# A change to a kernel

A Trainium2 kernel in Tile for eight cores. Each change is traced through the code before it is run; then its result is given, and at the end why.

## The inputs

From the reference program:

~~~python
kernel_name = 'mk_xattn_ffn_d2_seqx_r4_33d37f'
~~~

The reference program's inputs, by name, type and shape, before any split over the cores:

~~~text
x: bfloat16 [8, 256, 256]
ctx_1024: bfloat16 [8, 256, 256]
L0_xattn_ln1_w: bfloat16 [256]
L0_xattn_ln1_b: bfloat16 [256]
L0_xattn_ln2_w: bfloat16 [256]
L0_xattn_ln2_b: bfloat16 [256]
L0_xattn_Wq: bfloat16 [256, 1024]
L0_xattn_Wkv: bfloat16 [256, 2048]
L0_xattn_Wo: bfloat16 [1024, 256]
L0_ffn_w_router: bfloat16 [16, 256]
L0_ffn_gate_up_proj: bfloat16 [16, 256, 1024]
L0_ffn_down_proj: bfloat16 [16, 512, 256]
L0_ffn_w_gate: bfloat16 [512, 256]
L0_ffn_w_up: bfloat16 [512, 256]
L0_ffn_w_down: bfloat16 [256, 512]
L1_xattn_Wq: bfloat16 [256, 256]
L1_xattn_bq: bfloat16 [256]
L1_xattn_Wk: bfloat16 [256, 256]
L1_xattn_bk: bfloat16 [256]
L1_xattn_Wv: bfloat16 [256, 256]
L1_xattn_bv: bfloat16 [256]
L1_xattn_Wo: bfloat16 [256, 256]
L1_xattn_bo: bfloat16 [256]
L1_ffn_gate_w: bfloat16 [8, 256]
L1_ffn_w_gate: bfloat16 [8, 1024, 256]
L1_ffn_w_up: bfloat16 [8, 1024, 256]
L1_ffn_w_down: bfloat16 [8, 256, 1024]
~~~

## The kernel

This version passes the check below.

~~~python
from concourse import mybir, bass
from concourse.kernels.custom_comms.mesh import tile_mesh_alltoall_device, tile_mesh_allgather_device
F32 = mybir.dt.float32
F16 = mybir.dt.float16
BF = mybir.dt.bfloat16
I32 = mybir.dt.int32
U32 = mybir.dt.uint32
A = mybir.AluOpType
AF = mybir.ActivationFunctionType
X = mybir.AxisListType.X
A8 = ("core_a", "core_b", "hbm")
G8 = [list(range(8))]
EPS = 1e-5
NE = 16
CAP = 56
NSLOT = 16 * CAP
def input_shard_spec():
    return {
        "x": (A8, None, None),
        "ctx_1024": (A8, None, None),
        "L1_ffn_w_gate": (A8, None, None),
        "L1_ffn_w_up": (A8, None, None),
        "L1_ffn_w_down": (A8, None, None),
    }
def kernel(tc, ins, outs):
    nc = tc.nc
    out = outs[0]
    V, S, P, T = nc.vector, nc.scalar, nc.gpsimd, nc.tensor
    with tc.sbuf_pool(name="sb", bufs=1) as sb, tc.psum_pool(name="ps", bufs=1) as pp:
        _body(tc, nc, V, S, P, T, sb, pp, ins, out)
def _body(tc, nc, V, S, P, T, sb, pp, ins, out):
    def big(dt=F32, name="big"):
        return pp.tile([128, 1024 if dt == F32 else 2048], dt, name=name, tag="big", bufs=3)
    def sm(dt=F32, name="sm"):
        return pp.tile([128, 512 if dt == F32 else 1024], dt, name=name, tag="sm", bufs=2)
    def t(shape, dt, name, tag=None, bufs=1):
        return sb.tile(shape, dt, name=name, tag=tag or name, bufs=bufs)
    def load(shape, src, name, eng=None, dt=BF):
        d = t(shape, dt, name)
        (eng or nc.sync).dma_start(out=d[:], in_=src)
        return d
    xin = load([128, 2, 256], ins["x"][0].rearrange("(h p) d -> p h d", p=128), "xin")
    cin = load([128, 2, 256], ins["ctx_1024"][0].rearrange("(h p) d -> p h d", p=128), "cin", nc.scalar)
    lnp = t([128, 4, 2], BF, "lnp")
    for i, n in ((0, "ln1_w"), (1, "ln1_b"), (2, "ln2_w"), (3, "ln2_b")):
        (nc.scalar if i < 2 else nc.sync).dma_start(out=lnp[:, i, :], in_=ins["L0_xattn_" + n].rearrange("(c p) -> p c", p=128))
    wq = load([128, 2, 1024], ins["L0_xattn_Wq"].rearrange("(c p) n -> p c n", p=128), "wq")
    wkv = t([128, 2, 2048], BF, "wkv")
    wkv_src = ins["L0_xattn_Wkv"].rearrange("(c p) n -> p c n", p=128)
    nc.sync.dma_start(out=wkv[:, :, 0:1024], in_=wkv_src[:, :, 0:1024])
    nc.sync.dma_start(out=wkv[:, :, 1024:2048], in_=wkv_src[:, :, 1024:2048])
    wo = load([128, 8, 256], ins["L0_xattn_Wo"].rearrange("(c p) n -> p c n", p=128), "wo")
    l1w = t([128, 4, 2, 256], BF, "l1w")
    for i, n in enumerate(["Wq", "Wk", "Wv", "Wo"]):
        nc.sync.dma_start(out=l1w[:, i], in_=ins["L1_xattn_" + n].rearrange("(c p) n -> p c n", p=128))
    wgn = t([64, 256], BF, "wgn")
    V.memset(wgn[:], 0.0)
    nc.sync.dma_start(out=wgn[0:16, :], in_=ins["L0_ffn_w_router"][:, :])
    nc.sync.dma_start(out=wgn[32:40, :], in_=ins["L1_ffn_gate_w"][:, :])
    brow = t([1, 2, 256], BF, "brow")
    for i, n in enumerate(["bv", "bo"]):
        nc.sync.dma_start(out=brow[:, i, :], in_=ins["L1_xattn_" + n].rearrange("(o n) -> o n", o=1))
    bcol = t([128, 2, 4], BF, "bcol")
    V.memset(bcol[:, 0, :], 0.0)
    V.memset(bcol[:, 1, :], 1.0)
    for i, n in enumerate(["bq", "bk"]):
        for j in range(4):
            nc.sync.dma_start(out=bcol[32 * j : 32 * j + 16, i, :], in_=ins["L1_xattn_" + n].rearrange("(c j i) -> j i c", c=4, j=4)[j])
    sgn = load([128, 4, 256], ins["L0_ffn_w_gate"].rearrange("(c p) n -> p c n", p=128), "sgn")
    sun = load([128, 4, 256], ins["L0_ffn_w_up"].rearrange("(c p) n -> p c n", p=128), "sun")
    sdn = load([128, 2, 512], ins["L0_ffn_w_down"].rearrange("(c p) n -> p c n", p=128), "sdn")
    wgu = t([128, 2, 2, 1024], BF, "wgu")
    wdn = t([128, 2, 4, 256], BF, "wdn")
    pid = nc.sync.partition_id()
    for e in range(2):
        nc.sync.dma_start(out=wgu[:, e], in_=ins["L0_ffn_gate_up_proj"][bass.ds(pid * 2 + e, 1)].rearrange("o (c p) n -> p (o c) n", p=128))
        nc.sync.dma_start(out=wdn[:, e], in_=ins["L0_ffn_down_proj"][bass.ds(pid * 2 + e, 1)].rearrange("o (c p) n -> p (o c) n", p=128))
    egn = load([128, 8, 256], ins["L1_ffn_w_gate"][0].rearrange("(c p) n -> p c n", p=128), "egn")
    eun = load([128, 8, 256], ins["L1_ffn_w_up"][0].rearrange("(c p) n -> p c n", p=128), "eun")
    edn = load([128, 2, 1024], ins["L1_ffn_w_down"][0].rearrange("(c p) n -> p c n", p=128), "edn")
    def ident(dt, name):
        i = t([128, 128], dt, name)
        P.memset(i[:], 0.0)
        P.affine_select(out=i[:], in_=i[:], compare_op=A.not_equal, fill=1.0, base=0, pattern=[[-1, 128]], channel_multiplier=1)
        return i
    nhalf = t([128, 2], F32, "nhalf")
    V.memset(nhalf[:], -0.5)
    idb = ident(BF, "idb")
    id16 = ident(F16, "id16")
    e0 = t([128, 128], F16, "e0")
    V.memset(e0[:], 0.0)
    V.memset(e0[0:1, :], 1.0)
    V.memset(e0[64:65, :], 1.0)
    ngts = [t([128, 2, 128], F16, f"ngt{i}") for i in range(3)]
    for n in ngts:
        V.memset(n[:], 0.0)
    ones16 = t([128, 256], F16, "ones16")
    V.memset(ones16[:], 1.0)
    wps = sm(name="warm")
    for i in range(26):
        T.matmul(wps[:, 0:256], e0[:], ones16[:], start=True, stop=True)
    def ln_stats(src, name):
        st = t([128, 2, 6], F32, name + "_st")
        mv = t([128, 2, 2], F32, name + "_mv")
        for h in range(2):
            V.bn_stats(out=st[:, h, :], in_=src[:, h, :])
        for h in range(2):
            V.bn_aggr(out=mv[:, h, :], in_=st[:, h, :])
        return mv
    def rsq(dst, src_ap, name):
        ve = t([128, 2], F32, name + "_ve")
        V.tensor_scalar(ve[:], src_ap, EPS, None, A.add)
        return P.tensor_tensor(dst, ve[:], nhalf[:], A.pow)
    c16T = t([128, 2, 256], BF, "c16T")
    wqT = t([128, 2, 16, 32], BF, "wqT")
    wkT = t([128, 2, 16, 32], BF, "wkT")
    wvT = t([128, 2, 256], BF, "wvT")
    w1oT = t([128, 2, 256], BF, "w1oT")
    V.memset(wqT[:], 0.0)
    V.memset(wkT[:], 0.0)
    k1T = t([128, 4, 256], F16, "k1T")
    v1 = t([128, 2, 16, 17], F16, "v1")
    P.memset(v1[:, :, :, 16:17], 1.0)
    def l1_wtr(wi, eng=V.tensor_copy):
        dst = (wqT, wkT, wvT, w1oT)[wi]
        ps = big(BF, name="l1tr")
        for c in range(2):
            for o in range(2):
                T.transpose(ps[:, c * 256 + o * 128 : c * 256 + o * 128 + 128], l1w[:, wi, o, c * 128 : c * 128 + 128], idb[:])
        if wi < 2:
            eng(dst[:, :, :, 0:16], ps[:, 0:512].rearrange("p (c h i) -> p c h i", c=2, h=16))
        else:
            eng(dst[:], ps[:, 0:512].rearrange("p (c n) -> p c n", c=2))
    def l1_ctx():
        ps = big(BF, name="cT")
        for c in range(2):
            for h in range(2):
                T.transpose(ps[:, c * 256 + h * 128 : c * 256 + h * 128 + 128], cin[:, h, c * 128 : c * 128 + 128], idb[:])
        V.tensor_copy(c16T[:], ps[:, 0:512].rearrange("p (c n) -> p c n", c=2))
    def l1_k(cks):
        ps = big(name="k1p")
        for ck in cks:
            for c in range(2):
                T.matmul(ps[:, ck * 256 : ck * 256 + 256], wkT[:, c].rearrange("p h i -> p (h i)")[:, ck * 128 : ck * 128 + 128], c16T[:, c, :], start=c == 0, stop=c == 1)
            S.activation(k1T[:, ck, :], ps[:, ck * 256 : ck * 256 + 256], AF.Identity, bias=bcf[:, 1, ck : ck + 1])
    bob = t([128, 256], BF, "bob")
    def l1_v():
        ps = big(name="v1p")
        for h in range(2):
            o = ps[:, h * 256 : h * 256 + 256]
            for c in range(2):
                T.matmul(o, c16T[:, c, h * 128 : h * 128 + 128], wvT[:, c, :], start=c == 0, stop=False)
            T.matmul(o, ones16[0:1, 0:128], brow[:, 0, :], start=False, stop=True)
        T.matmul(ps[:, 512:768], ones16[0:1, 0:128], brow[:, 1, :], start=True, stop=True)
        S.copy(v1[:, :, :, 0:16], ps[:, 0:512].rearrange("p (a h i) -> p a h i", a=2, h=16))
        S.copy(bob[:], ps[:, 512:768])
    cmv = ln_stats(cin, "c0")
    xmv = ln_stats(xin, "x0")
    vv = t([128, 2, 2], F32, "vv")
    V.tensor_scalar(vv[:, 0], cmv[:, :, 1], EPS, None, A.add)
    V.tensor_scalar(vv[:, 1], xmv[:, :, 1], 1.0 + EPS, EPS * EPS, A.mult, A.add)
    rr = t([128, 2, 2], F32, "rr")
    P.tensor_tensor(rr[:], vv[:], nhalf[:].unsqueeze(1).to_broadcast([128, 2, 2]), A.pow)
    ch = t([128, 2, 256], F16, "ch")
    xh = t([128, 2, 256], F16, "xh")
    for h in range(2):
        V.tensor_scalar(ch[:, h], cin[:, h], cmv[:, h, 0:1], rr[:, 0, h : h + 1], A.subtract, A.mult)
    for h in range(2):
        V.tensor_scalar(xh[:, h], xin[:, h], xmv[:, h, 0:1], rr[:, 1, h : h + 1], A.subtract, A.mult)
    lnpf = t([128, 4, 2], F32, "lnpf")
    V.tensor_copy(lnpf[:], lnp[:])
    kvT = t([128, 2, 512], F16, "kvT")
    for src, off, wi in ((ch, 0, 0), (xh, 256, 2)):
        ps = sm(F16)
        for c in range(2):
            for h in range(2):
                T.transpose(ps[:, c * 256 + h * 128 : c * 256 + h * 128 + 128], src[:, h, c * 128 : c * 128 + 128], id16[:])
        for c in range(2):
            if c == 0:
                V.tensor_scalar(kvT[:, c, off : off + 256], ps[:, c * 256 : c * 256 + 256], lnpf[:, wi, c : c + 1], lnpf[:, wi + 1, c : c + 1], A.mult, A.add)
            else:
                S.activation(kvT[:, c, off : off + 256], ps[:, c * 256 : c * 256 + 256], AF.Identity, scale=lnpf[:, wi, c : c + 1], bias=lnpf[:, wi + 1, c : c + 1])
    id32 = ident(F32, "id32")
    tri = t([128, 128], F16, "tri")
    P.memset(tri[:], 1.0)
    P.affine_select(out=tri[:], in_=tri[:], compare_op=A.is_gt, fill=0.0, base=0, pattern=[[1, 128]], channel_multiplier=-1)
    iota16 = t([128, 16], F32, "iota16")
    P.iota(iota16[:], [[1, 16]], base=0, channel_multiplier=0, allow_small_or_imprecise_dtypes=True)
    iotar = t([128, 64, 8], F16, "iotar")
    P.iota(iotar[:], [[1, 64], [0, 8]], base=0, channel_multiplier=0, allow_small_or_imprecise_dtypes=True)
    pid10 = t([128, 8], F32, "pid10")
    pid11 = t([128, 8], F32, "pid11")
    P.iota(pid10[:], [[2 * CAP, 8]], base=1, channel_multiplier=1, allow_small_or_imprecise_dtypes=True)
    P.iota(pid11[:], [[2 * CAP, 8]], base=CAP - 62, channel_multiplier=1, allow_small_or_imprecise_dtypes=True)
    P.affine_select(out=pid10[:], in_=pid10[:], compare_op=A.is_gt, fill=-1.0, base=CAP, pattern=[[0, 8]], channel_multiplier=-1)
    P.affine_select(out=pid11[:], in_=pid11[:], compare_op=A.is_gt, fill=0.0, base=-63, pattern=[[0, 8]], channel_multiplier=1)
    P.affine_select(out=pid11[:], in_=pid11[:], compare_op=A.is_gt, fill=0.0, base=64 + CAP, pattern=[[0, 8]], channel_multiplier=-1)
    P.tensor_tensor(pid10[:], pid10[:], pid11[:], A.add)
    ng1s = [t([128, 2, 128], F16, f"ng1{ck}") for ck in range(4)]
    for n in ng1s:
        P.memset(n[:], 0.0)
    iotam = t([128, NSLOT], F16, "iotam")
    P.iota(iotam[:], [[1, NSLOT]], base=1, channel_multiplier=0, allow_small_or_imprecise_dtypes=True)
    e64 = t([1, 16], F16, "e64")
    P.iota(e64[:], [[CAP, 16]], base=1, channel_multiplier=0, allow_small_or_imprecise_dtypes=True)
    afw = t([128, 2, 4, 32], F32, "afw")
    P.memset(afw[:], 0.0)
    sel2 = t([128, 2, 128], F32, "sel2")
    P.memset(sel2[:], 0.0)
    for g in range(4):
        P.affine_select(out=sel2[:], in_=sel2[:], compare_op=A.not_equal, fill=1.0, base=-32 * g, pattern=[[-1, 2], [0, 128]], channel_multiplier=1)
    ngw = t([128, 512], F16, "ngw")
    P.memset(ngw[:], 0.0)
    bcf = t([128, 2, 4], F32, "bcf")
    P.tensor_scalar(bcf[:, 0, :], bcol[:, 0, :], 1.0 / 16.0, None, A.mult)
    P.tensor_copy(bcf[:, 1, :], bcol[:, 1, :])
    qTs = [t([128, 2, 256], F16, f"qT{g}") for g in range(4)]
    kTs = [t([128, 2, 512], F16, f"kT{g}") for g in range(4)]
    v0s = [[t([128, 8, 65], F16, f"v0{k}{n}") for n in range(2)] for k in range(4)]
    for n in range(2):
        for k in range(4):
            P.memset(v0s[k][n][:, :, 64:65], 1.0)
    o0s = [None] * 8
    oTs = [None] * 8
    ngTs, pts, avs = [None] * 8, [[None, None] for _ in range(8)], [None] * 8
    def proj_qk(g):
        ps = sm(name="pq")
        for i in range(2):
            p = 2 * g + i
            for c in range(2):
                T.matmul(ps[:, i * 256 : i * 256 + 256], wq[:, c, p * 128 : p * 128 + 128], kvT[:, c, 256:512], start=c == 0, stop=c == 1)
        S.mul(qTs[g][:], ps[:].rearrange("p (a b) -> p a b", a=2), 0.125)
        ps = big(name="pk")
        for i in range(2):
            p = 2 * g + i
            for c in range(2):
                T.matmul(ps[:, i * 512 : i * 512 + 512], wkv[:, c, p * 128 : p * 128 + 128], kvT[:, c, :], start=c == 0, stop=c == 1)
        if g == 1:
            S.copy(kTs[g][:].rearrange("p a b -> p (a b)"), ps[:])
        else:
            S.copy(kTs[g][:, 0, :], ps[:, 0:512])
            V.tensor_copy(kTs[g][:, 1, :], ps[:, 512:1024])
    def proj_v(a, n):
        ps = big(name="pv")
        for k in range(2):
            for c in range(2):
                tk = 2 * a + k
                T.matmul(ps[:, k * 512 : k * 512 + 512], kvT[:, c, tk * 128 : tk * 128 + 128], wkv[:, c, 1024 + n * 512 : 1536 + n * 512], start=c == 0, stop=c == 1)
        S.copy(v0s[2 * a][n][:, :, 0:64], ps[:, 0:512].rearrange("p (a b) -> p a b", a=8))
        S.copy(v0s[2 * a + 1][n][:, :, 0:64], ps[:, 512:1024].rearrange("p (a b) -> p a b", a=8))
    last_exp, exp3, o0_i = [None], [None], [None]
    def s_half(p, h):
        ps = big(name="s0")
        for j in range(2):
            r = slice(64 * j, 64 * j + 64)
            T.matmul(ps[:, j * 512 : j * 512 + 512], qTs[p // 2][r, p % 2, h * 128 : h * 128 + 128], kTs[p // 2][r, p % 2, :], start=True, stop=True)
        V.tensor_reduce(ngts[p % 3][:, h, 0:128].rearrange("p (j c) -> p j c", j=2)[:, :, 0], ps[:].rearrange("p (j k) -> p j k", j=2), X, A.max, negate=True)
    def ng_o_tr(i):
        ps = sm(F16, name="ngps")
        d = t([128, 2, 256], F16, f"ngo{i}")
        lo, hi = (0 if i >= 4 else 1), (2 if i <= 8 else 1)
        if i >= 4:
            for h in range(2):
                T.transpose(ps[:, h * 128 : h * 128 + 128], o0s[i - 4][:, h].rearrange("p a b -> p (a b)"), id16[:])
            oTs[i - 4] = d[:, 0]
        if i <= 8:
            for h in range(2):
                T.transpose(ps[:, 256 + h * 128 : 384 + h * 128], ngts[(i - 1) % 3][:, h, :], id16[:])
            ngTs[i - 1] = d[:, 1]
        S.copy(d[:, lo:hi], ps[:, lo * 256 : hi * 256].rearrange("p (a b) -> p a b", a=hi - lo))
    def st_half(p, a):
        ps = big(name="st0")
        for kc2 in range(2):
            kc = 2 * a + kc2
            for j in range(2):
                r = slice(64 * j, 64 * j + 64)
                T.matmul(ps[:, j * 512 + kc2 * 256 : j * 512 + kc2 * 256 + 256], kTs[p // 2][r, p % 2, kc * 128 : kc * 128 + 128], qTs[p // 2][r, p % 2, :], start=True, stop=False)
            for j in range(2):
                r = slice(64 * j, 64 * j + 64)
                T.matmul(ps[:, j * 512 + kc2 * 256 : j * 512 + kc2 * 256 + 256], e0[r, :], ngTs[p][r, :], start=False, stop=True)
        pt = t([128, 2, 2, 256], F16, "pt", bufs=6)
        last_exp[0] = S.activation(pt[:], ps[:].rearrange("p (j k q) -> p j k q", j=2, k=2), AF.Exp)
        pts[p][a] = pt
        if p == 3:
            exp3[0] = last_exp[0]
    def av(p):
        ps = sm(name="av")
        pv = ps[:, 0:260].rearrange("p (h j d) -> p h j d", h=2, j=2)
        for j in range(2):
            for h in range(2):
                for kc in range(4):
                    T.matmul(pv[:, h, j, :], pts[p][kc // 2][:, j, kc % 2, h * 128 : h * 128 + 128], v0s[kc][p // 4][:, 2 * (p % 4) + j, :], start=kc == 0, stop=kc == 3)
        rc = t([128, 2, 2, 1], F32, "rc", bufs=2)
        V.reciprocal(rc[:], pv[:, :, :, 64:65])
        o0s[p] = t([128, 2, 2, 64], F16, "o0", bufs=3)
        o0_i[0] = V.tensor_tensor(o0s[p][:], pv[:, :, :, 0:64], rc[:].to_broadcast([128, 2, 2, 64]), A.mult)
    wsum = t([64, 1], F32, "wsum")
    wgc = t([64, 256], F32, "wgc")
    wgT = t([128, 2, 64], F32, "wgT")
    def wg_center():
        junk = t([64, 256], BF, "junk")
        with tc.issue_after(exp3[0].ins):
            S.activation(junk[:], wgn[:], AF.Identity, accum_out=wsum[:])
        S.mul(wsum[:], wsum[:], -1.0 / 256.0)
        S.activation(wgc[:], wgn[:], AF.Identity, bias=wsum[:])
    def wg_tr():
        ps = sm(name="rtp")
        for c in range(2):
            T.transpose(ps[:, c * 64 : c * 64 + 64], wgc[:, c * 128 : c * 128 + 128], id32[0:64, 0:64])
        V.tensor_copy(wgT[:], ps[:, 0:128].rearrange("p (a b) -> p a b", a=2))
    wops = [None]
    def wo_acc(p):
        if p == 0:
            wops[0] = big(name="wops")
        for h in range(2):
            m = T.matmul(wops[0][:, h * 512 : h * 512 + 256], oTs[p][:, h * 128 : h * 128 + 128], wo[:, p, :], start=p == 0, stop=p == 7)
        return m
    def l1_w():
        with tc.issue_after(o0_i[0].ins):
            l1_wtr(1)
            l1_ctx()
    if True:
        proj_qk(0)
        for i in range(11):
            if i < 8:
                s_half(i, 0)
            if 3 <= i <= 10:
                av(i - 3)
            if 1 <= i:
                ng_o_tr(i)
            if 2 <= i <= 8:
                st_half(i - 2, 1)
            if i < 8:
                s_half(i, 1)
            if 1 <= i <= 8:
                st_half(i - 1, 0)
            if i == 8:
                st_half(7, 1)
            for f, *k in {0: [(proj_v, 0, 0), (proj_qk, 1)], 1: [(proj_v, 1, 0)], 2: [(proj_qk, 2)], 3: [(proj_v, 0, 1)], 4: [(proj_qk, 3), (wg_center,)], 5: [(proj_v, 1, 1)], 8: [(wg_tr,)], 9: [(wo_acc, p) for p in range(5)] , 10: [(l1_w,)]}.get(i, []):
                f(*k)
    eg_i = [None]
    def tr_blocks(dst, blocks, dt=BF, eng=None):
        for g in range(0, len(blocks), 8):
            n = min(8, len(blocks) - g)
            ps = big(dt, name="trp")
            for i in range(n):
                eg_i[0] = T.transpose(ps[:, i * 128 : i * 128 + 128], blocks[g + i], idb[:])
            (eng or S.copy)(dst[:, g * 128 : (g + n) * 128], ps[:, 0 : n * 128])
    sgT = t([128, 2, 512], BF, "sgT")
    suT = t([128, 2, 512], BF, "suT")
    sdT = t([128, 4, 256], BF, "sdT")
    def preload(func, after):
        with tc.issue_after(after.ins):
            S.preload_act_table(func)
    def warm(n, after, cols=512, pool=None):
        with tc.issue_after(after.ins):
            w = (pool or big)(name="warm")
            for i in range(n):
                T.matmul(w[:, 0:cols], e0[:], ngw[:, 0:cols], start=True, stop=True)
    preload(AF.Silu, last_exp[0])
    for p in range(5, 7):
        wo6 = wo_acc(p)
    with tc.issue_after(wo6.ins):
        ng_o_tr(11)
    wo_acc(7)
    l1_k((0, 1))
    l1_k((2, 3))
    x1 = t([128, 2, 256], F32, "x1")
    for h in range(2):
        V.tensor_tensor(x1[:, h], wops[0][:, h * 512 : h * 512 + 256], xin[:, h], A.add)
    tr_i = [None]
    def rows_c(src):
        ps = sm(name="xTp")
        for h in range(2):
            for c in range(2):
                tr_i[0] = T.transpose(ps[:, c * 256 + h * 128 : c * 256 + h * 128 + 128], src[:, h, c * 128 : c * 128 + 128], id32[:])
        xT = t([128, 2, 256], F32, "xT32", bufs=1)
        S.copy(xT[:, 0], ps[:, 0:256])
        S.copy(xT[:, 1], ps[:, 256:512])
        return xT
    def norm_rs(src, name):
        mv = ln_stats(src, name)
        rs = t([128, 2], F32, name + "_rs")
        rsq(rs[:], mv[:, :, 1], name)
        return mv, rs
    def norm16(src, mv, rs, name, after):
        xf = t([128, 2, 256], F16, name + "_f")
        with tc.issue_after(after.ins):
            for h in range(2):
                V.tensor_scalar(xf[:, h], src[:, h], mv[:, h, 0:1], rs[:, h : h + 1], A.subtract, A.mult)
        return xf
    def tr16(src, name):
        ps = sm(F16, name=name + "p")
        for c in range(2):
            for h in range(2):
                T.transpose(ps[:, c * 256 + h * 128 : c * 256 + h * 128 + 128], src[:, h, c * 128 : c * 128 + 128], id16[:])
        xT = t([128, 2, 256], F16, name)
        S.copy(xT[:], ps[:, 0:512].rearrange("p (c n) -> p c n", c=2))
        return xT
    x1T = rows_c(x1)
    warm(2, tr_i[0])
    mv1, rs1 = norm_rs(x1, "n1")
    ps = sm(name="lgp")
    for h in range(2):
        for c in range(2):
            lg_mm = T.matmul(ps[:, h * 16 : h * 16 + 16], x1T[:, c, h * 128 : h * 128 + 128], wgT[:, c, 0:16], start=c == 0, stop=c == 1)
    with tc.issue_after(lg_mm.ins):
        l1_wtr(0, S.copy)
        l1_wtr(3, S.copy)
        l1_wtr(2, S.copy)
    lgs = t([128, 2, 16], F32, "lgs")
    V.tensor_copy(lgs[:], ps[:, 0:32].rearrange("p (a b) -> p a b", a=2))
    mx8 = t([128, 2, 8], F32, "mx8")
    ix8 = t([128, 2, 8], U32, "ix8")
    ixf = t([128, 2], F32, "ixf")
    oh = t([128, 2, 16], F16, "oh")
    for h in range(2):
        V.max(out=mx8[:, h, :], in_=lgs[:, h, :])
    sc = t([128, 2], F32, "sc")
    P.tensor_tensor(sc[:], mx8[:, :, 0], rs1[:], A.mult)
    sc_i = S.activation(sc[:], sc[:], AF.Tanh, scale=0.5)
    with tc.issue_after(lg_mm.ins), tc.issue_after(sc_i.ins):
        tr_blocks(sgT[:].rearrange("p a b -> p (a b)"), [sgn[:, f, c * 128 : c * 128 + 128] for c in range(2) for f in range(4)])
    for h in range(2):
        V.max_index(out=ix8[:, h, :], in_max=mx8[:, h, :], in_values=lgs[:, h, :])
    V.tensor_copy(ixf[:], ix8[:, :, 0])
    for h in range(2):
        oh_i = V.tensor_scalar(oh[:, h, :], iota16[:], ixf[:, h : h + 1], None, A.is_equal)
    xf16 = norm16(x1, mv1, rs1, "n1", oh_i)
    ps = sm(name="cump")
    for o in (0, 32):
        T.matmul(ps[:, o : o + 16], tri[:], oh[:, 0, :], start=True, stop=o == 0)
        if o:
            T.matmul(ps[:, o : o + 16], ones16[0:1, 0:128], e64[:], start=False, stop=True)
        T.matmul(ps[:, o + 16 : o + 32], ones16[:, 0:128], oh[:, 0, :], start=True, stop=False)
        cum_mm = T.matmul(ps[:, o + 16 : o + 32], tri[:], oh[:, 1, :], start=False, stop=o == 0)
        if o:
            cum_mm = T.matmul(ps[:, o + 16 : o + 32], ones16[0:1, 0:128], e64[:], start=False, stop=True)
    with tc.issue_after(cum_mm.ins), tc.issue_after(sc_i.ins):
        P.tensor_scalar(sc[:], sc[:], 0.5, 0.5, A.mult, A.add)
        tr_blocks(suT[:].rearrange("p a b -> p (a b)"), [sun[:, f, c * 128 : c * 128 + 128] for c in range(2) for f in range(4)])
        xfT = tr16(xf16, "xfT")
    ohm = t([128, 2, 16], F32, "ohm")
    V.scalar_tensor_tensor(ohm[:], ps[:, 0:32].rearrange("p (a b) -> p a b", a=2), CAP - 0.5, oh[:], A.is_lt, A.mult)
    tmp = t([128, 2, 16], F32, "tmp")
    V.tensor_tensor(tmp[:], ps[:, 32:64].rearrange("p (a b) -> p a b", a=2), ohm[:], A.mult)
    pos = t([128, 2], F32, "pos")
    V.reduce_sum(pos[:], tmp[:], X)
    gp = t([128, 2, NSLOT], F16, "gp", tag="wo")
    snd0 = t([128, 8, 2, 2, CAP], F16, "snd0")
    NH = NSLOT // 2
    for q in range(2):
        for h in range(2):
            V.tensor_scalar(gp[:, h, q * NH : q * NH + NH], iotam[:, q * NH : q * NH + NH], pos[:, h : h + 1], sc[:, h : h + 1], A.is_equal, A.mult)
        xg = [sm(name="xgp0"), big(name="xgp1")]
        for c in range(2):
            for h in range(2):
                T.matmul(xg[c][:, 0:NH], xf16[:, h, c * 128 : c * 128 + 128], gp[:, h, q * NH : q * NH + NH], start=h == 0, stop=h == 1)
        for c in range(2):
            snd0_i = (S.copy if c == 0 else V.tensor_copy)(snd0[:, 4 * q : 4 * q + 4, :, c, :], xg[c][:, 0:NH].rearrange("p (a e s) -> p a e s", a=4, e=2))
    rcv0 = t([128, 8, 2, 2, CAP], F16, "rcv0")
    tile_mesh_alltoall_device(tc, rcv0[:].rearrange("p a e c s -> p a (e c s)"), snd0[:].rearrange("p a e c s -> p a (e c s)"), replica_groups=G8)
    with tc.issue_after(snd0_i.ins):
        l1_v()
    ovt = t([128, 2], F16, "ovt")
    V.tensor_scalar(ovt[:], pos[:], 0.5, None, A.is_lt)
    ohx = t([128, 2, 16], F16, "ohx")
    P.tensor_tensor(ohx[:], oh[:], ohm[:], A.subtract)
    ps = sm(name="ovn")
    for h in range(2):
        T.matmul(ps[0:1, 0:16], ones16[:, 0:1], ohx[:, h], start=h == 0, stop=h == 1)
    for h in range(2):
        T.matmul(ps[0:1, 16:17], ones16[:, 0:1], ovt[:, h : h + 1], start=h == 0, stop=h == 1)
    ovi = t([1, 17], I32, "ovi")
    V.tensor_copy(ovi[:], ps[0:1, 0:17])
    pos16 = t([128, 2, 128], F16, "pos16")
    for h in range(2):
        V.tensor_scalar(pos16[:, h, :], ones16[:, 0:128], pos[:, h : h + 1], None, A.mult)
    ps = sm(name="posr")
    for h in range(2):
        T.matmul(ps[:, h * 128 : h * 128 + 128], pos16[:, h, :], id16[:], start=True, stop=True)
    posr = t([128, 256], F16, "posr")
    V.tensor_copy(posr[:], ps[:, 0:256])
    PT = t([128, 8, 256], F16, "PT", tag="wq")
    for c in range(8):
        V.tensor_scalar(PT[:, c, :], posr[:], pid10[:, c : c + 1], None, A.is_equal)
    hsT = t([128, 4, 256], F16, "hsT")
    psg, psu = big(name="shg"), big(name="shu")
    for pso, w in ((psg, sgT), (psu, suT)):
        for f in range(4):
            for c in range(2):
                T.matmul(pso[:, f * 256 : f * 256 + 256], w[:, c, f * 128 : f * 128 + 128], xfT[:, c, :], start=c == 0, stop=c == 1)
    sil = t([128, 1024], F16, "sil", bufs=2)
    S.activation(sil[:], psg[:], AF.Silu)
    V.tensor_tensor(hsT[:].rearrange("p a b -> p (a b)"), psu[:], sil[:], A.mult)
    h0T = [t([128, 2, 512], F16, f"h0T{i}", tag=f"kT{i}") for i in range(4)]
    for h in h0T:
        P.memset(h[:, :, 8 * CAP :], 0.0)
    for e in range(2):
        rv = [rcv0[:, :, e, c, :] for c in range(2)]
        for f in range(4):
            ps = big(name="gu")
            for gi in range(2):
                for c in range(2):
                    T.matmul(ps[:, gi * 512 : gi * 512 + 8 * CAP], wgu[:, e, c, gi * 512 + f * 128 : gi * 512 + f * 128 + 128], rv[c], start=c == 0, stop=c == 1)
            s1 = t([128, 512], F16, "s1l", bufs=3)
            last_silu = S.activation(s1[:, 0 : 8 * CAP], ps[:, 0 : 8 * CAP], AF.Silu)
            V.tensor_tensor(h0T[2 * e + f // 2][:, f % 2, 0 : 8 * CAP], ps[:, 512 : 512 + 8 * CAP], s1[:, 0 : 8 * CAP], A.mult)
    ysn0 = t([128, 8, 256], F16, "ysn0", tag="snd0")
    for m in range(4):
        ps = sm(name="y0")
        for b2 in range(2):
            b = 2 * m + b2
            for f in range(4):
                for e in range(2):
                    y0_mm = T.matmul(ps[64 * e : 64 * e + 64, b2 * 256 : b2 * 256 + 256], h0T[2 * e + f // 2][:, f % 2, b * CAP : b * CAP + 64], wdn[:, e, f, :], start=f == 0, stop=f == 3)
        (V.tensor_copy if m % 2 else S.copy)(ysn0[:, 2 * m : 2 * m + 2, :], ps[:].rearrange("p (a b) -> p a b", a=2))
    yrc0 = t([128, 8, 256], F16, "yrc0", tag="l1w")
    tile_mesh_alltoall_device(tc, yrc0[:], ysn0[:], replica_groups=G8)
    def egtr(w, k, eng=None):
        dst, src = ((egT, egn), (euT, eun), (edT, edn))[w]
        blocks = [src[:, f, c * 128 : c * 128 + 128] for c in range(2) for f in range(8)] if w < 2 else [src[:, h, f * 128 : f * 128 + 128] for f in range(8) for h in range(2)]
        tr_blocks(dst[:].rearrange("p a b -> p (a b)")[:, k * 512 : k * 512 + 512], blocks[k * 4 : k * 4 + 4], eng=eng)
    egT = t([128, 2, 1024], BF, "egT")
    euT = t([128, 2, 1024], BF, "euT")
    edT = t([128, 8, 256], BF, "edT")
    with tc.issue_after(y0_mm.ins):
        tr_blocks(sdT[:].rearrange("p a b -> p (a b)"), [sdn[:, h, f * 128 : f * 128 + 128] for f in range(4) for h in range(2)], eng=V.tensor_copy)
        for k in range(4):
            egtr(0, k, V.tensor_copy)
    novf = nc.values_load(ovi[0:1, 16:17], min_val=0, max_val=256)
    with tc.If(novf > 0):
        ixo = t([128, 2], F32, "ixo")
        V.scalar_tensor_tensor(ixo[:], ixf[:], 1.0, ovt[:], A.add, A.mult)
        V.tensor_scalar(ixo[:], ixo[:], -1.0, None, A.add)
        ect = t([128, 1], F32, "ect")
        V.memset(ect[:], 0.0)
        with tc.For_i(0, 16, 1) as e:
            wgo = t([128, 2, 1024], BF, "wgo", tag="wkv")
            wdo = t([128, 4, 256], BF, "wdo", tag="sgn")
            nc.sync.dma_start(out=wgo[:], in_=ins["L0_ffn_gate_up_proj"][bass.ds(e, 1)].rearrange("o (c p) n -> p (o c) n", p=128))
            nc.sync.dma_start(out=wdo[:], in_=ins["L0_ffn_down_proj"][bass.ds(e, 1)].rearrange("o (c p) n -> p (o c) n", p=128))
            om = t([128, 2], F32, "om")
            V.scalar_tensor_tensor(om[:], ixo[:], ect[:], sc[:], A.is_equal, A.mult)
            V.tensor_scalar(ect[:], ect[:], 1.0, None, A.add)
            xo = t([128, 2, 256], F16, "xo")
            for h in range(2):
                V.tensor_scalar(xo[:, h], xf16[:, h], om[:, h : h + 1], None, A.mult)
            ps = sm(F16, name="xoT")
            for c in range(2):
                for h in range(2):
                    T.transpose(ps[:, c * 256 + h * 128 : c * 256 + h * 128 + 128], xo[:, h, c * 128 : c * 128 + 128], id16[:])
            xoT = t([128, 2, 256], F16, "xoT")
            V.tensor_copy(xoT[:], ps[:, 0:512].rearrange("p (c n) -> p c n", c=2))
            hoT = t([128, 4, 256], F16, "hoT")
            for f in range(4):
                ps = sm(name="guo")
                for gi in range(2):
                    for c in range(2):
                        T.matmul(ps[:, gi * 256 : gi * 256 + 256], wgo[:, c, gi * 512 + f * 128 : gi * 512 + f * 128 + 128], xoT[:, c, :], start=c == 0, stop=c == 1)
                so = t([128, 256], F16, "so")
                S.activation(so[:], ps[:, 0:256], AF.Silu)
                V.tensor_tensor(hoT[:, f, :], ps[:, 256:512], so[:], A.mult)
            ps = sm(name="yo")
            for h in range(2):
                for f in range(4):
                    T.matmul(ps[:, h * 256 : h * 256 + 256], hoT[:, f, h * 128 : h * 128 + 128], wdo[:, f, :], start=f == 0, stop=f == 3)
            V.tensor_tensor(x1[:], ps[:].rearrange("p (a b) -> p a b", a=2), x1[:], A.add)
    x2 = t([128, 2, 256], F32, "x2")
    for h in range(2):
        ps = sm(name="cmb")
        o = ps[:, 0:256]
        for f in range(4):
            T.matmul(o, hsT[:, f, h * 128 : h * 128 + 128], sdT[:, f, :], start=f == 0, stop=False)
        for c in range(8):
            cmb_mm = T.matmul(o, PT[:, c, h * 128 : h * 128 + 128], yrc0[:, c, :], start=False, stop=c == 7)
        V.tensor_tensor(x2[:, h], o, x1[:, h], A.add)
    warm(6, cmb_mm)
    preload(AF.Exp, last_silu)
    x2h = t([128, 2, 256], F16, "x2h")
    n2 = []
    for h in range(2):
        st = t([128, 6], F32, f"n2st{h}")
        mv = t([128, 2], F32, f"n2mv{h}")
        ve = t([128, 1], F32, f"n2ve{h}")
        rs = t([128, 1], F32, f"n2rs{h}")
        V.bn_stats(out=st[:], in_=x2[:, h, :])
        V.bn_aggr(out=mv[:], in_=st[:])
        n2v = V.tensor_scalar(ve[:], mv[:, 1:2], EPS, None, A.add)
        n2p = P.tensor_tensor(rs[:], ve[:], nhalf[:, 0:1], A.pow)
        n2.append((mv, rs))
    with tc.issue_after(n2v.ins):
        for h in range(2):
            V.tensor_scalar(x2h[:, h], x2[:, h], n2[h][0][:, 0:1], n2[h][1][:], A.subtract, A.mult)
    x2T = t([128, 2, 256], F16, "x2T")
    ps = sm(F16, name="x2tp")
    for c in range(2):
        for h in range(2):
            T.transpose(ps[:, c * 256 + h * 128 : c * 256 + h * 128 + 128], x2h[:, h, c * 128 : c * 128 + 128], id16[:])
    V.tensor_copy(x2T[:, 0], ps[:, 0:256])
    V.tensor_copy(x2T[:, 1], ps[:, 256:512])
    x2b = t([128, 2, 256], F32, "x2b")
    with tc.issue_after(n2p.ins):
        P.tensor_tensor(x2b[:], x2[:], bob[:].unsqueeze(1).to_broadcast([128, 2, 256]), A.add)
    q1T = t([128, 4, 256], F16, "q1T")
    def l1_q(ck):
        ps = sm(name="q1p")
        for c in range(2):
            T.matmul(ps[:, 0:256], wqT[:, c].rearrange("p h i -> p (h i)")[:, ck * 128 : ck * 128 + 128], x2T[:, c, :], start=c == 0, stop=c == 1)
        S.activation(q1T[:, ck, :], ps[:, 0:256], AF.Identity, scale=1.0 / 16.0, bias=bcf[:, 0, ck : ck + 1])
    o1 = t([128, 2, 16, 16], F16, "o1")
    q1as, pt1s = [None] * 4, [[None] * 2 for _ in range(4)]
    def l1_s(ck, jj):
        ps = big(name="s1")
        for h in range(2):
            for j2 in range(2):
                j = 2 * jj + j2
                r = slice(32 * j, 32 * j + 32)
                T.matmul(ps[:, j2 * 512 + h * 256 : j2 * 512 + h * 256 + 256], q1T[r, ck, h * 128 : h * 128 + 128], k1T[r, ck, :], start=True, stop=True, tile_position=(32 * j, 0))
        V.tensor_reduce(
            ng1s[ck][:].rearrange("p h (j c) -> p j h c", j=4)[:, 2 * jj : 2 * jj + 2, :, 16],
            ps[:].rearrange("p (j h k) -> p j h k", j=2, h=2), X, A.max, negate=True)
    def l1_ng(ck):
        ps = sm(F16, name="ng1p")
        for h in range(2):
            T.transpose(ps[:, h * 128 : h * 128 + 128], ng1s[ck][:, h, :], id16[:])
        q1as[ck] = t([128, 256], F16, "q1a", bufs=2)
        V.tensor_tensor(q1as[ck][:], ps[:, 0:256], q1T[:, ck, :], A.add)
    st1_mm = [None]
    def l1_st(ck, jj):
        ps = big(name="st1")
        for kc in range(2):
            for j2 in range(2):
                j = 2 * jj + j2
                r = slice(32 * j, 32 * j + 32)
                st1_mm[0] = T.matmul(ps[:, j2 * 512 + kc * 256 : j2 * 512 + kc * 256 + 256], k1T[r, ck, kc * 128 : kc * 128 + 128], q1as[ck][r, :], start=True, stop=True, tile_position=(32 * j, 0))
        pt = t([128, 2, 2, 256], F16, "pt1", tag="pt", bufs=6)
        S.activation(pt[:], ps[:].rearrange("p (j k q) -> p j k q", j=2, k=2), AF.Exp)
        pt1s[ck][jj] = pt
    av1_mm = [None]
    def l1_av(ck):
        ps = sm(name="av1")
        pv = ps[:, 0:136].rearrange("p (h j d) -> p h j d", h=2, j=4)
        for j in range(4):
            for h in range(2):
                for kc in range(2):
                    av1_mm[0] = T.matmul(pv[:, h, j, :], pt1s[ck][j // 2][:, j % 2, kc, h * 128 : h * 128 + 128], v1[:, kc, 4 * ck + j, :], start=kc == 0, stop=kc == 1)
        rc = t([128, 2, 4, 1], F32, "rc1", bufs=2)
        V.reciprocal(rc[:], pv[:, :, :, 16:17])
        V.tensor_tensor(o1[:, :, 4 * ck : 4 * ck + 4, :], pv[:, :, :, 0:16], rc[:].to_broadcast([128, 2, 4, 16]), A.mult)
    l1_q(0)
    for i in range(7):
        if i < 4:
            l1_s(i, 0)
        if 1 <= i <= 4:
            l1_ng(i - 1)
        if 2 <= i <= 5:
            l1_st(i - 2, 1)
        if 3 <= i:
            l1_av(i - 3)
        if i < 4:
            l1_s(i, 1)
            if i < 3:
                l1_q(i + 1)
        if 1 <= i <= 4:
            l1_st(i - 1, 0)
    warm(3, st1_mm[0])
    warm(3, av1_mm[0])
    o1T = t([128, 2, 256], F16, "o1T")
    ps = sm(F16, name="o1tp")
    for c in range(2):
        for h in range(2):
            T.transpose(ps[:, c * 256 + h * 128 : c * 256 + h * 128 + 128], o1[:, h, 8 * c : 8 * c + 8, :].rearrange("p a b -> p (a b)"), id16[:])
    V.tensor_copy(o1T[:], ps[:, 0:512].rearrange("p (c n) -> p c n", c=2))
    ps = sm(name="wo1p")
    for h in range(2):
        o = ps[:, h * 256 : h * 256 + 256]
        for c in range(2):
            wo_mm = T.matmul(o, o1T[:, c, h * 128 : h * 128 + 128], w1oT[:, c, :], start=c == 0, stop=c == 1)
    x3 = t([128, 2, 256], F32, "x3")
    for h in range(2):
        V.tensor_tensor(x3[:, h], ps[:, h * 256 : h * 256 + 256], x2b[:, h], A.add)
    warm(2, wo_mm)
    x3T = rows_c(x3)
    warm(2, tr_i[0])
    mv3, rs3 = norm_rs(x3, "n3")
    ps = sm(name="gtp")
    for h in range(2):
        for c in range(2):
            gt_mm = T.matmul(ps[:, h * 8 : h * 8 + 8], x3T[:, c, h * 128 : h * 128 + 128], wgT[:, c, 32:40], start=c == 0, stop=c == 1)
    gl = ps[:, 0:16].rearrange("p (h e) -> p h e", h=2)
    gm = t([128, 2], F32, "gm")
    V.tensor_reduce(gm[:], gl, X, A.max)
    gd = t([128, 2, 8], F32, "gd")
    gd_i = V.tensor_tensor(gd[:], gl, gm[:].unsqueeze(2).to_broadcast([128, 2, 8]), A.subtract)
    xl16 = norm16(x3, mv3, rs3, "n3", gd_i)
    gs = t([128, 2], F32, "gs")
    for h in range(2):
        gexp = S.activation(gd[:, h], gd[:, h], AF.Exp, scale=rs3[:, h : h + 1], accum_out=gs[:, h : h + 1])
    gr = t([128, 2], F32, "gr")
    V.reciprocal(gr[:], gs[:])
    with tc.issue_after(gt_mm.ins), tc.issue_after(gexp.ins):
        for k in range(3):
            egtr(1, k)
    V.tensor_tensor(afw[:, :, :, 0:2], gd[:].rearrange("p h (g i) -> p h g i", g=4), gr[:].unsqueeze(2).unsqueeze(3).to_broadcast([128, 2, 4, 2]), A.mult)
    af = t([128, 2, 8], F32, "af")
    V.tensor_copy(af[:].rearrange("p h (g i) -> p h g i", g=4), afw[:, :, :, 0:2])
    af16 = t([128, 2, 8], F16, "af16")
    P.tensor_copy(af16[:], af[:])
    naf = t([128, 2, 8], F32, "naf")
    V.tensor_scalar(naf[:], af[:], -1.0, None, A.mult)
    ps = sm(name="aftp")
    for h in range(2):
        at_mm = T.transpose(ps[:, h * 128 : h * 128 + 128], afw[:, h].rearrange("p g i -> p (g i)"), id32[:])
    warm(2, at_mm)
    afT = t([128, 256], F32, "afT")
    V.tensor_copy(afT[:], ps[:, 0:256])
    rka = t([128, 2, 4], F32, "rka")
    rkv = t([128, 2, 4], F32, "rkv")
    arow = [big(name="ar0"), big(name="ar1")]
    for i in range(2):
        for g in (0, 2, 1, 3):
            ar_mm = T.matmul(arow[g // 2][:, (g % 2) * 512 + i * 256 : (g % 2) * 512 + i * 256 + 256], sel2[32 * g : 32 * g + 32, i, :], afT[32 * g : 32 * g + 32, :], start=True, stop=True, tile_position=(32 * g, 0))
    with tc.issue_after(ar_mm.ins):
        edp = big(BF, name="edp")
        for f in range(8):
            for h in range(2):
                ed_mm = T.transpose(edp[:, (2 * f + h) * 128 : (2 * f + h) * 128 + 128], edn[:, h, f * 128 : f * 128 + 128], idb[:])
    warm(6, ed_mm, pool=sm)
    sg1 = t([128, 8, 256], F16, "sg1", tag="gate_a")
    sg2 = t([128, 8, 256], F16, "sg2", tag="gate_b")
    for i in range(2):
        for g2 in range(2):
            for h in range(2):
                k = (g2 * 2 + i) * 2 + h
                row = slice(g2 * 512 + i * 256, g2 * 512 + i * 256 + 256)
                e = 2 * g2 + i
                S.activation(sg1[:, k, :], arow[0][:, row], AF.Sign, bias=naf[:, h, e : e + 1], accum_out=rka[:, h, e : e + 1])
                V.tensor_scalar(sg2[:, k, :], arow[1][:, row], af[:, h, 4 + e : 5 + e], 0.0, A.is_gt, A.add, accum_out=rkv[:, h, e : e + 1])
    mk = t([128, 2, 8], F16, "mk")
    V.tensor_scalar(mk[:, :, 0:4], rka[:], -127.5, None, A.is_lt)
    V.tensor_scalar(mk[:, :, 4:8], rkv[:], 63.5, None, A.is_lt)
    ps = sm(name="slp")
    T.matmul(ps[:, 0:8], tri[:], mk[:, 0, :], start=True, stop=True)
    T.matmul(ps[:, 8:16], ones16[:, 0:128], mk[:, 0, :], start=True, stop=False)
    sl_mm = T.matmul(ps[:, 8:16], tri[:], mk[:, 1, :], start=False, stop=True)
    warm(2, sl_mm)
    sl = t([128, 2, 8], F16, "slot")
    um = t([128, 2, 8], F32, "um")
    V.tensor_scalar(um[:], mk[:], -1000.0, 1000.0, A.mult, A.add)
    V.tensor_tensor(sl[:], ps[:, 0:16].rearrange("p (h e) -> p h e", h=2), um[:], A.add)
    pg = t([128, 2, 64, 8], F16, "pg")
    for h in range(2):
        V.tensor_tensor(pg[:, h], iotar[:], sl[:, h].unsqueeze(1).to_broadcast([128, 64, 8]), A.is_equal)
    snd = t([128, 8, 2, 64], F16, "snd")
    ps = big(name="xgl")
    for c in range(2):
        for h in range(2):
            T.matmul(ps[:, c * 512 : c * 512 + 512], xl16[:, h, c * 128 : c * 128 + 128], pg[:, h].rearrange("p s e -> p (s e)"), start=h == 0, stop=h == 1)
    snd_v = V.tensor_copy(snd[:, :, 0, :], ps[:, 0:512].rearrange("p (s e) -> p e s", e=8))
    snd_c = S.copy(snd[:, :, 1, :], ps[:, 512:1024].rearrange("p (s e) -> p e s", e=8))
    rcv = t([128, 8, 2, 64], F16, "rcv")
    tile_mesh_alltoall_device(tc, rcv[:].rearrange("p a b c -> p a (b c)"), snd[:].rearrange("p a b c -> p a (b c)"), replica_groups=G8)
    pgg = t([128, 2, 64, 8], F16, "pgg")
    for h in range(2):
        V.tensor_tensor(pgg[:, h], pg[:, h], af16[:, h].unsqueeze(1).to_broadcast([128, 64, 8]), A.mult)
    pgT = t([64, 8, 256], F16, "pgT", tag="edn")
    for e4 in range(2):
        ps = sm(F16, name="pgtp")
        for e in range(4):
            for h in range(2):
                pg_mm = T.transpose(ps[0:64, e * 256 + h * 128 : e * 256 + h * 128 + 128], pgg[:, h, :, e4 * 4 + e], id16[:])
        pgT_c = V.tensor_copy(pgT[:, e4 * 4 : e4 * 4 + 4, :], ps[0:64, 0:1024].rearrange("p (e n) -> p e n", e=4))
    with tc.issue_after(pg_mm.ins):
        egtr(1, 3, V.tensor_copy)
    warm(2, eg_i[0])
    preload(AF.Silu, snd_c)
    with tc.issue_after(pgT_c.ins):
        for k in range(4):
            V.tensor_copy(edT[:, 2 * k : 2 * k + 2, :], edp[:, k * 512 : k * 512 + 512].rearrange("p (a b) -> p a b", a=2))
    rv = [rcv[:, :, c, :] for c in range(2)]
    h1T = [t([128, 512], F16, f"h1T{i}", tag=f"v0{i // 2}{i % 2}") for i in range(8)]
    for f in range(8):
        ps = big(name="e1")
        for gi, w in enumerate((egT, euT)):
            for c in range(2):
                T.matmul(ps[:, gi * 512 : gi * 512 + 512], w[:, c, f * 128 : f * 128 + 128], rv[c], start=c == 0, stop=c == 1)
        s1 = t([128, 512], F16, "s1l", bufs=3)
        S.activation(s1[:], ps[:, 0:512], AF.Silu)
        V.tensor_tensor(h1T[f][:, :], ps[:, 512:1024], s1[:], A.mult)
    ysn = t([64, 8, 256], F16, "ysn", tag="egn")
    for m in range(4):
        ps = sm(name="y1")
        for f in range(8):
            y1_mm = T.matmul(ps[:, 0:256], h1T[f][:, m * 128 : m * 128 + 128], edT[:, f, :], start=f == 0, stop=f == 7)
        V.tensor_copy(ysn[:, 2 * m, :], ps[0:64, 0:256])
        S.copy(ysn[:, 2 * m + 1, :], ps[64:128, 0:256])
    yrc = t([64, 8, 256], F16, "yrc", tag="eun")
    tile_mesh_alltoall_device(tc, yrc[:], ysn[:], replica_groups=G8)
    warm(8, y1_mm)
    fo = t([128, 2, 256], BF, "fo")
    ev = [t([128, 8, 256], BF, f"ev{h}", tag=["wkv", "wq"][h]) for h in range(2)]
    for h in range(2):
        ps = sm(name="fin")
        for e in range(8):
            T.matmul(ps[:, 0:256], pgT[:, e, h * 128 : h * 128 + 128], yrc[:, e, :], start=e == 0, stop=e == 7)
        V.tensor_tensor(fo[:, h], ps[:, 0:256], x3[:, h], A.add)
    with tc.collective(replica_groups=G8, shared_outs=[ev[0][:], ev[1][:]], sems=2) as cc:
        sems = list(cc.sems)
        for h in range(2):
            cc.remote_dma_broadcast_einops(ev[h][:], fo[:, h], remote_sem=sems[h], repeat="R p f -> S p R f")
        for h in range(2):
            cc.wait_inc(sems[h], 16, acquire=[ev[h][:]])
    for h in range(2):
        nc.sync.dma_start(out=out[:, h * 128 : h * 128 + 128, :].rearrange("r p d -> p r d"), in_=ev[h][:])
~~~

## The check

Each version is built for the chip and then run in the instruction-level simulator with its race detector on. The run must end, and the outputs must be finite and agree with the reference within bounds. A version can fail by a data race, a semaphore race, a deadlock, NaN or inf, wrong values, a read of memory that it has not written, or a refusal by the build. The simulator fills memory that was never written with NaN and refuses most reads of bytes that still belong to an earlier tile. Tile gives a tile its slot at its first write; tiles of one tag take their slots in the order in which the code first writes them, while other ready work may be reordered; a deadlock over slots is found when the kernel is built.

## Change 1, to the kernel above

~~~diff
--- before.py
+++ after.py
@@ -141,8 +141,9 @@
         ps = big(name="k1p")
         for ck in cks:
             for c in range(2):
-                T.matmul(ps[:, ck * 256 : ck * 256 + 256], wkT[:, c].rearrange("p h i -> p (h i)")[:, ck * 128 : ck * 128 + 128], c16T[:, c, :], start=c == 0, stop=c == 1)
+                m = T.matmul(ps[:, ck * 256 : ck * 256 + 256], wkT[:, c].rearrange("p h i -> p (h i)")[:, ck * 128 : ck * 128 + 128], c16T[:, c, :], start=c == 0, stop=c == 1)
             S.activation(k1T[:, ck, :], ps[:, ck * 256 : ck * 256 + 256], AF.Identity, bias=bcf[:, 1, ck : ck + 1])
+        return m
     bob = t([128, 256], BF, "bob")
     def l1_v():
         ps = big(name="v1p")
@@ -362,9 +363,9 @@
         wo6 = wo_acc(p)
     with tc.issue_after(wo6.ins):
         ng_o_tr(11)
-    wo_acc(7)
-    l1_k((0, 1))
-    l1_k((2, 3))
+    k01 = l1_k((0, 1))
+    with tc.issue_after(k01.ins):
+        wo_acc(7)
     x1 = t([128, 2, 256], F32, "x1")
     for h in range(2):
         V.tensor_tensor(x1[:, h], wops[0][:, h * 512 : h * 512 + 256], xin[:, h], A.add)
@@ -398,7 +399,8 @@
         S.copy(xT[:], ps[:, 0:512].rearrange("p (c n) -> p c n", c=2))
         return xT
     x1T = rows_c(x1)
-    warm(2, tr_i[0])
+    with tc.issue_after(tr_i[0].ins):
+        l1_k((2, 3))
     mv1, rs1 = norm_rs(x1, "n1")
     ps = sm(name="lgp")
     for h in range(2):
@@ -485,14 +487,14 @@
     for c in range(8):
         V.tensor_scalar(PT[:, c, :], posr[:], pid10[:, c : c + 1], None, A.is_equal)
     hsT = t([128, 4, 256], F16, "hsT")
-    psg, psu = big(name="shg"), big(name="shu")
-    for pso, w in ((psg, sgT), (psu, suT)):
-        for f in range(4):
+    def shared_in(w, fs):
+        ps = big(name="shi")
+        for f in fs:
             for c in range(2):
-                T.matmul(pso[:, f * 256 : f * 256 + 256], w[:, c, f * 128 : f * 128 + 128], xfT[:, c, :], start=c == 0, stop=c == 1)
+                T.matmul(ps[:, f * 256 : f * 256 + 256], w[:, c, f * 128 : f * 128 + 128], xfT[:, c, :], start=c == 0, stop=c == 1)
+        return ps
     sil = t([128, 1024], F16, "sil", bufs=2)
-    S.activation(sil[:], psg[:], AF.Silu)
-    V.tensor_tensor(hsT[:].rearrange("p a b -> p (a b)"), psu[:], sil[:], A.mult)
+    S.activation(sil[:], shared_in(sgT, range(4))[:], AF.Silu)
     h0T = [t([128, 2, 512], F16, f"h0T{i}", tag=f"kT{i}") for i in range(4)]
     for h in h0T:
         P.memset(h[:, :, 8 * CAP :], 0.0)
@@ -525,9 +527,16 @@
     euT = t([128, 2, 1024], BF, "euT")
     edT = t([128, 8, 256], BF, "edT")
     with tc.issue_after(y0_mm.ins):
-        tr_blocks(sdT[:].rearrange("p a b -> p (a b)"), [sdn[:, h, f * 128 : f * 128 + 128] for f in range(4) for h in range(2)], eng=V.tensor_copy)
-        for k in range(4):
+        tr_blocks(sdT[:].rearrange("p a b -> p (a b)"), [sdn[:, h, f * 128 : f * 128 + 128] for f in range(4) for h in range(2)])
+        for f2 in range(2):
+            psu = shared_in(suT, range(2 * f2, 2 * f2 + 2))
+            V.tensor_tensor(hsT[:, 2 * f2 : 2 * f2 + 2].rearrange("p a b -> p (a b)"), psu[:, f2 * 512 : f2 * 512 + 512], sil[:, f2 * 512 : f2 * 512 + 512], A.mult)
+        for k in range(2):
             egtr(0, k, V.tensor_copy)
+    cmb = [big(name=f"cmb{h}") for h in range(2)]
+    for h in range(2):
+        for f in range(4):
+            T.matmul(cmb[h][:, 0:256], hsT[:, f, h * 128 : h * 128 + 128], sdT[:, f, :], start=f == 0, stop=False)
     novf = nc.values_load(ovi[0:1, 16:17], min_val=0, max_val=256)
     with tc.If(novf > 0):
         ixo = t([128, 2], F32, "ixo")
@@ -568,14 +577,13 @@
             V.tensor_tensor(x1[:], ps[:].rearrange("p (a b) -> p a b", a=2), x1[:], A.add)
     x2 = t([128, 2, 256], F32, "x2")
     for h in range(2):
-        ps = sm(name="cmb")
-        o = ps[:, 0:256]
-        for f in range(4):
-            T.matmul(o, hsT[:, f, h * 128 : h * 128 + 128], sdT[:, f, :], start=f == 0, stop=False)
+        o = cmb[h][:, 0:256]
         for c in range(8):
             cmb_mm = T.matmul(o, PT[:, c, h * 128 : h * 128 + 128], yrc0[:, c, :], start=False, stop=c == 7)
         V.tensor_tensor(x2[:, h], o, x1[:, h], A.add)
-    warm(6, cmb_mm)
+    with tc.issue_after(cmb_mm.ins):
+        for k in range(2, 4):
+            egtr(0, k, S.copy)
     preload(AF.Exp, last_silu)
     x2h = t([128, 2, 256], F16, "x2h")
     n2 = []
~~~

### Trace

1. The diff, hunk by hunk.
   - `l1_k` keeps its last matmul in `m` and returns it. Tag `big`; banks unchanged.
   - `wo_acc(7)` moves behind `k01 = l1_k((0, 1))` under `tc.issue_after(k01.ins)`. Touches `wops`, tag `big`.
   - `warm(2, tr_i[0])` goes; `l1_k((2, 3))` takes its place behind `tr_i[0]`. Tag `big`.
   - The `shg`/`shu` pair becomes the helper `shared_in(w, fs)`, one `big` tile per call. Only the gate half runs here, into `sil`.
   - After `y0_mm`: `sdT` copies move from VectorE to ScalarE, the up half runs in two calls, and `egtr(0, k)` runs for k = 0, 1 only. Then `cmb` takes two `big` tiles, and the first four matmuls per h run before the `If`.
   - After the `If`: the eight `PT` matmuls finish each group in `cmb[h]`; `warm(6, cmb_mm)` becomes `egtr(0, 2)` and `egtr(0, 3)` with `S.copy`.

2. PSUM budget. `big` is 1024 fp32, 4096 bytes, two banks; three bufs make six banks. `sm` is one bank with two bufs. The total is 8 banks, and no tag is added. Any trouble must come from lifetimes.

3. Is `m` always bound? `cks` has two entries and c runs 0, 1, so `m` is the matmul for ck = 1 with c = 1 (or ck = 3). It stands after both loops in the function body. It closes.

4. Can `k01` and `wo_acc(7)` wait on each other? `k01` reads `wkT` and `c16T`, written by `l1_wtr(1)` and `l1_ctx()` at i = 10 behind `o0_i[0]`, which is the VectorE product in `av(7)`. It also needs `bcf`, written by GpSimd before the loop. None of those reads `wops`. `wo_acc(7)` reads `oTs[7]`, set by `ng_o_tr(11)`, traced before `k01`, and the new edge runs from `wo_acc(7)` to `k01` only. There is no cycle through data.

5. Could slots close that cycle? First writes in tag `big` near there are `wops` (i = 9), `l1tr` and `cT` (i = 10), the `k01` tile, then the `k23` tile. `wops` stays live until `x1`, leaving two slots to rotate. `l1tr` is freed by the copy into `wkT`, `cT` by the copy into `c16T`, and `k01` by two ScalarE activations. None waits for `x1`. So `k01` gets a slot while `wops` is live, and `wo_acc(7)` follows.

6. Then `l1_k((2, 3))`: it waits for `tr_i[0]`, the last transpose of `rows_c(x1)`. That needs `x1`, which needs `wo_acc(7)`, which has no edge to `k23`. Its outputs are columns 512:768 and 768:1024, the second bank of its tile; the activations read exactly those columns with `bcf[:, 1, 2]` and `[:, 1, 3]`. `k1T` chunks 2 and 3 are first read in `l1_s(2, ...)` and `l1_s(3, ...)`, far later. The next `big` tiles, `l1_wtr(0)`, `(3)`, `(2)`, wait for `lg_mm`, which stands after `k23` in the code. No edge points backward.

7. Tag `wo` is reused by `gp`. Its first write waits for the last reader of `wo`, now `wo_acc(7)` behind `k01`. `gp` depends on `pos`, downstream of `x1` and so of `wo_acc(7)`. `k01` does not need `gp`. It closes.

8. `shared_in(sgT, range(4))`: f = 0..3 writes columns 0:256, 256:512, 512:768, 768:1024. Each f has c = 0 with start and c = 1 with stop. All 1024 columns are written before `S.activation(sil[:], ...)` reads all of them. Groups in one bank run one after another, so a `start` clears bits only of finished groups. The Trainium skill's PSUM page says `first_mm` clears bits and not data, so finished sums stay.

9. Up half, f2 = 0: fs = 0, 1, columns 0:512 written; the product reads `psu[:, 0:512]` and `sil[:, 0:512]` into `hsT[:, 0:2]`, 512 elements. f2 = 1: fs = 2, 3, columns 512:1024 written; the product reads 512:1024 of both into `hsT[:, 2:4]`. Does any read touch the unwritten half? No: each slice equals the written columns. VectorE has one PSUM input and one SBUF input, which is legal.

10. Do `sil`, `xfT` and `suT` survive to this later point? `sil` is its tag's only tile, and the loops use tag `s1l`. `xfT` and `suT` have tags of their own, not reused. `sun`, behind `suT`, is not retagged either. `wdo` reuses tag `sgn`, whose reads into `sgT` are unchanged. They survive.

11. `sdT` through `S.copy`: one call of eight blocks, PSUM bf16 to SBUF bf16, a form ScalarE already had for `sgT`. Reading PSUM in any dtype is legal for ScalarE. The later matmuls get `sdT` by tile dependence.

12. Two `cmb` tiles hold two of three `big` slots across the `If`. First-write order: eight `gu`, one `sdT` transpose tile, two `shi`, two `egtr`, `cmb0`, `cmb1`. Each predecessor is drained by a copy or product that does not need `cmb`. Inside the `If` the PSUM tiles are `xoT`, `guo` and `yo`, all `sm`. So no `big` slot is requested there, and two held slots cannot starve the loop.

13. Does the open accumulation survive the `If`? `cmb[0]` and `cmb[1]` use different bank pairs, each with one start at f = 0. Between f = 3 and c = 0, transposes and matmuls with start write only other live tiles, hence other banks. The bits set at columns 0:256 remain, so `start=False` at c = 0 adds. c = 7 stops the group. Each sum still has 4 + 8 terms.

14. Does hoisting change a value? The hoisted matmuls read `hsT` and `sdT`, which the `If` body never writes. `x1`, which the body updates, is read only by `x2` after it. So an overflow on any core still reaches `x2`.

15. The moved `egtr`: k = 0, 1 fill flat columns 0:1024 of `egT`, the c = 0 half; k = 2, 3 fill 1024:2048, the c = 1 half. All four still run before the `e1` loop. `egn` is retagged by `ysn` much later, after those reads. `egtr(0, 2)` can take the third slot, and `egtr(0, 3)` a slot freed by its copy or by `x2`. Its transposes follow `cmb_mm` on TensorE, and `x2` does not wait for them. The subsequent `s1` tiles draw on the same freed slots.

16. Bank conflicts: VectorE reads `cmb[0]` for `x2` while TensorE may write `cmb[1]`, another bank. Earlier both halves were `sm` tiles of one bank each, so this is no worse. Within `k1p` and `shi`, ScalarE or VectorE reads beside TensorE writes share a bank only inside one tile, where Tile orders the pair.

17. Removed `warm` blocks wrote PSUM that nobody read, and `cmb_mm` and `tr_i[0]` are still bound for their users. Collectives and their buffers `rcv0`, `yrc0`, `rcv` and `yrc` are unchanged, and the `preload` calls keep their anchors. The Silu of `sil` still precedes `last_silu` in code.

18. Weighing: no fault was found. The riskiest new access is the `PT` matmul with `start=False` into `cmb[h]` after the `If`. It is closed by `cmb = [big(name=f"cmb{h}") for h in range(2)]` with only `sm` tiles inside the branch, so nothing clears those banks and no slot is starved. The remaining doubt is builder treatment of a PSUM group open over a branch, which no printed line forbids. The forecast is a pass.

Verdict before the run: it passes the check (chance of passing: 86 in 100).

### Result

The version passed the check.

## Why change 1 passed

A near version deadlocked:

~~~text
concourse.bass_interp.DeadlockException: Deadlock detected!
Tile xoT_1380 (needed by I-1352, BassTileConditionalBlock from kernel.py::539) is waiting for a slot of tag 'sm' of pool 'ps' (bufs=2); all of that tag's slots are held by cmb0_1328, cmb1_1329.
If the tiles on a line above must be live at the same time, raise bufs= for their tag or give some of them another tag.
Core 0, ins I-1439, InstTensorTensor from kernel.py::581 deadlocked waiting for instruction I-1429, InstTensorTensor from kernel.py::575 to complete in instruction I-1439
[cut]
~~~

From that version to this one:

~~~diff
--- before.py
+++ after.py
@@ -142,6 +142,7 @@
         for ck in cks:
             for c in range(2):
-                T.matmul(ps[:, ck * 256 : ck * 256 + 256], wkT[:, c].rearrange("p h i -> p (h i)")[:, ck * 128 : ck * 128 + 128], c16T[:, c, :], start=c == 0, stop=c == 1)
+                m = T.matmul(ps[:, ck * 256 : ck * 256 + 256], wkT[:, c].rearrange("p h i -> p (h i)")[:, ck * 128 : ck * 128 + 128], c16T[:, c, :], start=c == 0, stop=c == 1)
             S.activation(k1T[:, ck, :], ps[:, ck * 256 : ck * 256 + 256], AF.Identity, bias=bcf[:, 1, ck : ck + 1])
+        return m
     bob = t([128, 256], BF, "bob")
     def l1_v():
@@ -363,7 +364,7 @@
     with tc.issue_after(wo6.ins):
         ng_o_tr(11)
-    wo_acc(7)
-    l1_k((0, 1))
-    l1_k((2, 3))
+    k01 = l1_k((0, 1))
+    with tc.issue_after(k01.ins):
+        wo_acc(7)
     x1 = t([128, 2, 256], F32, "x1")
     for h in range(2):
@@ -399,5 +400,6 @@
         return xT
     x1T = rows_c(x1)
-    warm(2, tr_i[0])
+    with tc.issue_after(tr_i[0].ins):
+        l1_k((2, 3))
     mv1, rs1 = norm_rs(x1, "n1")
     ps = sm(name="lgp")
@@ -532,5 +534,5 @@
         for k in range(2):
             egtr(0, k, V.tensor_copy)
-    cmb = [sm(name=f"cmb{h}") for h in range(2)]
+    cmb = [big(name=f"cmb{h}") for h in range(2)]
     for h in range(2):
         for f in range(4):
~~~

The easiest place to break was the accumulation now held open across the `If`. Each `cmb` tile gets its first four matmuls before the branch and frees its slot only after `x2` reads it. `x2` also reads `x1`, which the branch may update.

In the near version the tiles came from `sm(name=f"cmb{h}")`. Tag `sm` has `bufs=2`, so both slots were taken. The branch's first PSUM tile is `sm(F16, name="xoT")`. The message says xoT_1380, needed by the conditional block, waits while "all of that tag's slots are held by cmb0_1328, cmb1_1329". `x2` waits for the branch, and the branch waits for the slots that `x2` would free.

Here `cmb = [big(name=f"cmb{h}") for h in range(2)]` takes two of the three `big` slots. The branch asks only for `xoT`, `guo` and `yo`, all `sm`, so it can run. The third `big` slot can serve `egtr(0, 2)`. The sums stay sound because each `cmb` has its own banks and one `start=f == 0`.

The deciding rule is that a slot stays held until its tile's last access. It comes from the message and the `bufs` counts in the code. The other three hunks of the diff between the two versions concern the `l1_k` order, which the message does not name.

The trace in hindsight. Step 12 decided it: it counted two `cmb` tiles against three `big` slots, and saw that `xoT`, `guo` and `yo` all use `sm`. Step 13 closed the accumulation side. Recounted, `big` takes six banks and `sm` two, and each `cmb` group sums 4 + 8 matmuls. The result settles the doubt in step 18 about a PSUM group left open over the branch: the build and the simulator accept it. Whether the run's routing entered the overflow branch is not shown, and no chip run is shown.

To carry over. When matmuls of an accumulation are hoisted above an `If`, count the slots their tiles hold until the later read against the tags that the branch's own tiles request. Here two `sm` slots starved the branch, while two of three `big` slots did not.
